# A change to a kernel

A Trainium2 kernel in raw Bass. Each change is traced through the code before it is run; then its result is given, and at the end why.

## The inputs

From the reference program:

~~~python
kernel_name = 'mk_audio_tower_d1_tok_audfeat4096_r4_b67b80'
~~~

The reference program's inputs, by name, type and shape:

~~~text
x: float32 [32, 256, 256]
L0_tok_W_proj: float32 [1024, 1024]
L0_tok_b_proj: float32 [1024]
L0_tok_ln_g: float32 [1024]
L0_tok_ln_b: float32 [1024]
L0_tok_W_wgen: float32 [1024, 40]
L0_tok_b_wgen: float32 [40]
L0_tok_W_ff: float32 [1024, 1024]
L0_tok_b_ff: float32 [1024]
L0_attn_w_qkv: float32 [1536, 1024]
L0_attn_b_qkv: float32 [1536]
L0_attn_w_o: float32 [1024, 512]
L0_attn_b_o: float32 [1024]
L0_ffn_up: float32 [16, 64, 256]
L0_ffn_down: float32 [16, 256, 64]
L0_ffn_perm: int32 [1024]
~~~

## The kernel

This version passes the check below. Parts that the changes do not touch are left out, as marked.

~~~python
import concourse.bass as bass
from concourse import mybir
from contextlib import ExitStack
BATCH, FRAMES, CHANNELS, STRIDE = 32, 256, 256, 4
SEQ = FRAMES // STRIDE
D = CHANNELS * STRIDE
TOKENS = BATCH * SEQ
P = 128
KB = D // P
N = 512
CH = TOKENS // N
TILES = N // P
TAPS, CONV_HEADS = 5, 8
LOGITS = TAPS * CONV_HEADS
PART = 512
HEAD = 64
PAIRS = PART // P
FF_HEADS, FF_IN, FF_MID = 16, 64, 256
# ... lines 19 to 23 left out
UNITS = TILES * CONV_HEADS
LINE = SEQ * UNITS
SEQ_ROWS = SEQ + TAPS - 1
BAND = P * 2192
def audio_tower(nc, x_t, w_proj, w_ff, w_gen, w_qkv_t, w_o_t, up, down, vecs, perm, *outs):
# ... lines 29 to 37 left out
    with ctx:
        base = (nc.sbuf_base + 63) // 64 * 64
        def place(name, shape, dt, at):
            return nc.alloc_sbuf_tensor_at(name, shape, dt, offset=base + at)
        def sem(name):
            return ctx.enter_context(nc.semaphore(name))
        KIB = 1024
        R1, R2, CONST = 0, 64 * KIB, 128 * KIB
        STAGE = CONST + 7 * KIB
        LNT = STAGE + 8 * KIB
        E = LNT + 10 * KIB
        ident = place("ident", [P, P], F32, CONST)
        fold = place("fold", [P, LOGITS], F32, CONST + 1792)
        mean_w = place("mean_w", [P, P], F32, CONST + 512)
        negs = place("negs", [P, SEQ], F32, CONST + 1024)
        vec = place("vec", [P, VECS], F32, CONST + 1536)
        valid = place("valid", [P, TAPS], F32, CONST + 1984)
        eps = place("eps", [P, 1], F32, CONST + 2016)
        rows = place("rows", [P, KB], I32, CONST + 2048)
        masked = place("masked", [P, SEQ], U8, CONST + 2176)
        maskf = place("maskf", [P, SEQ], F32, LNT)
        wg = place("wg", [P, KB, 2, LOGITS], F32R, CONST + 2304)
        smax = place("smax", [P, 2, TILES], F32, CONST + 4992)
        ssum = place("ssum", [P, 2, TILES], F32, CONST + 5056)
        mx5 = place("mx5", [P, UNITS], F32, CONST + 5120)
        su5 = place("su5", [P, UNITS], F32, CONST + 5248)
        lg5 = place("lg5", [P, UNITS, TAPS], F32, CONST + 5376)
        wk5 = place("wk5", [P, TAPS, UNITS], F32, CONST + 6016)
        rstd4 = place("rstd4", [P, TILES], F32, CONST + 6656)
# ... lines 67 to 76 left out
        mean3 = place("mean3", [P, N], F32, LNT + 8 * KIB)
        wp_h = place("wp_h", [P, KB, D], F32R, R1)
        wp_l = place("wp_l", [P, KB, D], F32R, R1 + 32 * KIB)
        xa_h = place("xa_h", [P, KB, N], F32R, E)
        xa_l = place("xa_l", [P, KB, N], F32R, E + 16 * KIB)
        xs = place("xs", [P, KB, N], F32, R2)
        ho = place("ho", [P, KB, N], F32, R2 + 16 * KIB)
        zero = place("zero", [P, BAND // P], F32, R2 + 48 * KIB)
        mean_t = place("mean_t", [P, N], F32, E + 52 * KIB)
        db0 = place("db0", [P, KB, N], F32, R2 + 32 * KIB)
        band0 = place("band0", [P, SEQ, UNITS], F32, R2 + 48 * KIB)
        wf_h = place("wf_h", [P, KB, D], F32R, R2)
        wf_l = place("wf_l", [P, KB, D], F32R, R2 + 32 * KIB)
        db_late = place("db_late", [P, KB, N], F32, R1)
        db_next = place("db_next", [P, KB, N], F32, R1 + 16 * KIB)
        db = [db0, db_next, db_next, db_late]
# ... lines 93 to 98 stand in the diff
        lg = place("lg", [2 * LOGITS, N], F32, E + 40 * KIB)
        mt = place("mt", [P, N], F32, E + 42 * KIB)
        rt = place("rt", [P, N], F32, E + 44 * KIB)
        res = place("res", [P, 2, N], F32, E + 46 * KIB)
        fo = [place(f"fo{i}", [P, N], F32, at)
              for i, at in enumerate((E + 50 * KIB, E + 52 * KIB, LNT + 2 * KIB, LNT + 4 * KIB))]
        sq0 = place("sq0", [P, 2, N], F32, E + 32 * KIB)
        dc = place("dc", [P, KB, N], F32, R1 + 16 * KIB)
        vv = place("vv", [P, TILES, PART], F32, R1)
        wk_h = place("wk_h", [P, KB, PART], F32R, R1 + 32 * KIB)
        wk_l = place("wk_l", [P, KB, PART], F32R, R1 + 48 * KIB)
# ... lines 110 to 116 left out
        xc_h = place("xc_h", [P, KB, N], F32R, E)
        xc_l = place("xc_l", [P, KB, N], F32R, E + 16 * KIB)
        qk = place("qk", [P, 2, N], F32, E + 32 * KIB)
        pr = place("pr", [P, 2, N // 2], F32, E + 40 * KIB)
        pt = place("pt", [P, 2, N // 2], F32, E + 44 * KIB)
        vo = place("vo", [P, N], F32, E + 52 * KIB)
# ... lines 123 to 127 left out
        vs = place("vs", [P, PAIRS, N], F32, E + 16 * KIB)
        vs0 = place("vs0", [P, PAIRS, N], F32, LNT)
        h2 = [place(f"h2_{i}", [P, KB, N], F32, E + 32 * i * KIB) for i in range(2)]
# ... lines 131 to 135 left out
        sq8 = place("sq8", [P, KB, N], F32, E + 16 * KIB)
        dd = place("dd", [P, KB, N], F32, R2 + 48 * KIB)
        mtd = [place(f"mtd{i}", [P, N], F32, at) for i, at in enumerate((E + 48 * KIB, R2 + 8 * KIB))]
        rtd = [place(f"rtd{i}", [P, N], F32, at) for i, at in enumerate((E + 50 * KIB, R2 + 10 * KIB))]
        bank = [ctx.enter_context(nc.psum_tensor(f"bank{i}", [P, N], F32)) for i in range(8)]
        LN_BANK = 6
        const_ld = sem("const_ld")
        masks_ok = sem("masks_ok")
        w_ld = [sem(f"w_ld{i}") for i in range(RAW)]
        ff_used = sem("ff_used")
        w_hi = sem("w_hi")
        w_lo_v = sem("w_lo_v")
        w_lo_g = sem("w_lo_g")
        wg_ok = sem("wg_ok")
        wg_mm, wg_cent, wg_hi, wg_lo = sem("wg_mm"), sem("wg_cent"), sem("wg_hi"), sem("wg_lo")
        zero_ok, band_zeroed = sem("zero_ok"), sem("band_zeroed")
        a_ld = [sem(f"a_ld{k}") for k in range(KB)]
        a_hi, a_lo, a_used, a_mm, a_ev = (sem(s) for s in ("a_hi", "a_lo", "a_used", "a_mm", "a_ev"))
        a_st = [sem(f"a_st{g}") for g in range(2)]
        ln_sum, ln_vac, ln_mean, ln_d, ln_sq, ln_var, ln_std, ln_rstd = (
            sem(s) for s in ("ln_sum", "ln_vac", "ln_mean", "ln_d", "ln_sq", "ln_var", "ln_std", "ln_rstd"))
        st_copied, mean_st, rstd_st, mean3_ok = sem("st_copied"), sem("mean_st"), sem("rstd_st"), sem("mean3_ok")
        b_ld, y_cent = [sem(f"b_ld{n}") for n in range(CH)], sem("y_cent")
        xh_sc, y_scaled, y_b, yr_hi, yr_lo, yr_used, lg_ev, lgt_mm = (
# ... lines 160 to 166 stand in the diff
        fo_st = [sem(f"fo_st{i}") for i in range(4)]
        c_ld, xc_sc, xc_hi, xc_lo, xc_used = (sem(s) for s in ("c_ld", "xc_sc", "xc_hi", "xc_lo", "xc_used"))
        v_mm, v_ev, qk_mm, q_ev, k_ev = (
            sem(s) for s in ("v_mm", "v_ev", "qk_mm", "q_ev", "k_ev"))
        s_mm, s_masked, s_max, s_sub, s_exp, s_sum, s_rec, s_norm = (
            sem(s) for s in ("s_mm", "s_masked", "s_max", "s_sub", "s_exp", "s_sum", "s_rec", "s_norm"))
        pt_mm, pt_ev, pv_mm, vo_ev, vo_st = (
            sem(s) for s in ("pt_mm", "pt_ev", "pv_mm", "vo_ev", "vo_st"))
        vs_ld, vs_hi, vs_lo, vs_used, o_mm, o_ev = (
            sem(s) for s in ("vs_ld", "vs_hi", "vs_lo", "vs_used", "o_mm", "o_ev"))
        o_ld = [[sem(f"o_ld{i}{g}") for g in range(2)] for i in range(2)]
        o_st = [[sem(f"o_st{i}{g}") for g in range(2)] for i in range(2)]
        d_ld, d_cent = [sem(f"d_ld{i}") for i in range(2)], sem("d_cent")
        xd_sc, up_ld = sem("xd_sc"), sem("up_ld")
        g_ld = [[sem(f"g_ld{i}{k}") for k in range(KB)] for i in range(2)]
        d_st = [sem(f"d_st{k}") for k in range(KB)]
        up_mm, gelu_ok, g_used, d_ev, dn_ld = (
            sem(s) for s in ("up_mm", "gelu_ok", "g_used", "d_ev", "dn_ld"))
        def since(e, s, c, per, k):
            if isinstance(c, int):
                if c * per + k > 0:
                    e.wait_ge(s, c * per + k)
            else:
                e.wait_ge(s, c * per + k)
# ... lines 191 to 223 left out
        U_PROJ, U_FF, U_V, U_QK, U_O, U_END = 0, 16, 32, 40, 56, 64
        lo_before = [[sum(1 for u in units[:n] if u[3] == who) for n in range(len(units) + 1)] for who in "vg"]
        def one_seq(x, s):
            return x.rearrange("p (t s q) -> p s t q", s=2, q=SEQ)[:, s]
        def cv_out(n, h, s):
            return bank[cv_banks(n, h)[s]][:, 0:N // 2].rearrange("p (t q) -> p t q", q=SEQ)
# ... lines 230 to 234 left out
        def raw_load(e, u):
# ... lines 236 to 238 left out
            elif dead == KB:
# ... lines 240 to 263 left out
        def unit_hi(act, u):
            unit_landed(act, u)
            st, h, _ = unit_views(u)
            act.activation(h, st, ACT.Copy).then_inc(w_hi, 1)
# ... lines 268 to 283 left out
        def ln_mean_pe(pe, L):
            since(pe, ln_sum, L, 7, 7)
            since(pe, ln_std, L - 1, 1, 1)
            pe.matmul(bank[LN_BANK][:, :], mean_w[:, :], acc[:, :], start=True, stop=True).then_inc(ln_mean, 1)
        def ln_center_dve(v, L, k, src, dst):
            if k == 0:
                since(v, ln_mean, L, 1, 1)
# ... lines 291 to 308 left out
        def ln_var_pe(pe, L):
            since(pe, ln_vac, L, 7, 7)
            since(pe, ln_d, L, 8, 8)
            pe.matmul(bank[LN_BANK][:, :], mean_w[:, :], vacc[:, :], start=True, stop=True).then_inc(ln_var, 1)
# ... lines 313 to 324 left out
        def stat_copy_act(act, L, S):
            since(act, mean_st, S - 1, 16, 16)
            since(act, ln_d, L - 1, 8, 8)
            since(act, ln_mean, L, 1, 1)
            act.activation(mean_t[:, :], bank[LN_BANK][:, :], ACT.Copy).then_inc(st_copied, 1)
        def stat_center(e, L, S, k, src):
# ... lines 331 to 334 left out
            elif L < 3 * CH - 2 and k >= 2:
# ... lines 336 to 342 left out
        def stat_mean_pe(pe, L, b=LN_BANK):
            since(pe, ln_sum, L, 7, 7)
            pe.matmul(bank[b][:, :], mean_w[:, :], acc[:, :], start=True, stop=True).then_inc(ln_mean, 1)
        def stat_var_pe(pe, L, S, b=LN_BANK):
            since(pe, ln_vac, L, 7, 7)
            since(pe, st_copied, S, 1, 1)
            for t in range(TILES):
                if L < CH:
                    tokens = vacc[:, t * P:(t + 1) * P]
                else:
                    tokens = vacc[:, :].rearrange("q (p t) -> q t p", t=TILES)[:, t, :]
                mm = pe.matmul(bank[b][:, t:t + 1], tokens, mean_w[:, 0:1],
                               start=True, stop=True)
            mm.then_inc(ln_var, 1)
        def stat_std_act(act, L, b=LN_BANK):
# ... lines 358 to 361 left out
            act.activation(rstd4[:, :], bank[b][:, 0:TILES], ACT.Sqrt, bias=eps[:, 0:1]).then_inc(ln_std, 1)
# ... lines 363 to 367 left out
        def _(sp):
# ... lines 369 to 380 left out
            for u in range(U_FF, U_FF + 4):
                unit_load(sp, u)
            def a_load(c):
                for k in range(KB):
                    sp.wait_ge(a_lo, (c - 1) * KB + k + 1)
                    sp.dma_start(xs[:, k, :], x_t[k * P:(k + 1) * P, c * N:(c + 1) * N]).then_inc(a_ld[k], 16)
            def stat_store(S, i):
# ... lines 388 to 390 left out
                else:
# ... lines 392 to 395 left out
                    else:
                        sp.dma_start(stat_s[S, 1].rearrange("(p t) -> p t", t=TILES), rstd4[:, :]).then_inc(rstd_st, 16)
# ... lines 398 to 401 left out
            def b_load(n):
                for g in range(2):
                    sp.wait_ge(a_st[g], 16 * (n + 1))
                if n == 1:
                    sp.wait_ge(a_mm, CH * KB)
                elif n == 2:
                    sp.wait_ge(yt_mm, KB * n)
# ... lines 409 to 416 left out
            def band_skew(n):
                sp.wait_ge(sm5, n * 8 + 8)
                sp.wait_ge(band_zeroed, 16 * min(n + 2, CH))
                for s in range(2):
                    for tap in range(TAPS):
                        at = (s * SEQ_ROWS + tap) * LINE
                        dst = band_s[n][at:at + SEQ * (LINE + UNITS)].rearrange("(q n) -> q n", q=SEQ)[:, 0:UNITS]
                        sp.dma_start(dst, wk5[s * SEQ:(s + 1) * SEQ, tap, :]).then_inc(skewed, 16)
            def band_load(n):
                sp.wait_ge(skewed, 160 * (n + 1))
                if n == 0:
                    sp.wait_ge(band_zeroed, 16 * CH)
# ... lines 429 to 435 stand in the diff
                    sp.dma_start(dst[s * SEQ:(s + 1) * SEQ, :, :],
                                 band_s[n][at:at + SEQ * LINE].rearrange("(r n) -> r n", r=SEQ))\
                      .then_inc(band_ld[n % 2], 16)
            for c in range(CH):
                if c + 1 < CH:
                    a_load(c + 1)
                    band_zero(c + 1)
                if c == CH - 1:
                    b_load(0)
                    band_load(0)
# ... lines 446 to 453 left out
            for u in range(U_FF + 4, U_FF + 12):
                unit_load(sp, u)
            for u in range(U_FF + 12, U_V):
                unit_load(sp, u)
            def res_load(c, m):
                if 8 * c + m >= 2:
                    sp.wait_ge(ff_add, 8 * c + m - 1)
                sp.dma_start(res[:, m % 2, :], h0_s[c, :, m * N:(m + 1) * N]).then_inc(res_ld[m % 2], 16)
            def ff_store(c, m):
                sp.wait_ge(ff_add, 8 * c + m + 1)
                sp.dma_start(h1_s[c, :, m * N:(m + 1) * N], fo[m % 4][:, :]).then_inc(fo_st[m % 4], 16)
            def c_load(n):
                if n == 0:
                    sp.wait_ge(yt_mm, KB * (CH - 1))
                else:
                    sp.wait_ge(xc_lo, n * KB)
                for i in range(4):
                    sp.wait_ge(fo_st[i], 16 * 2 * (n + 1))
                sp.dma_start(dc[:, :, :], h1_s[n]).then_inc(c_ld, 16)
            for c in range(CH):
# ... lines 474 to 484 stand in the diff
                            raw_load(sp, u)
                    ff_store(c, m)
                    if m == 5 and c == CH - 2:
                        c_load(0)
                    if m + 2 < KB:
                        res_load(c, m + 2)
            for u in range(U_QK + 4, U_O):
                raw_load(sp, u)
            c_load(1)
            def vs_load(c):
                if c == 0:
                    sp.wait_ge(xc_sc, 8 * CH)
                elif c == 1:
# ... lines 498 to 502 left out
            def h2_load(c):
                if c == 0:
                    sp.wait_ge(qk_mm, 8 * CH)
                elif c == 1:
# ... lines 507 to 573 left out
        def _(g):
            for t, value in ((ident, 0.0), (mean_w, 1.0 / D), (eps, EPS), (valid, 1.0), (maskf, 1.0), (negs, MASKED), (fold, 0.0)):
                g.memset(t[:, :], value).then_inc(masks_ok, 1)
            g.wait_ge(masks_ok, 7)
            g.affine_select(out=ident[:, :], in_=ident[:, :], compare_op=ALU.not_equal, fill=1.0, base=0,
                            pattern=[[-1, P]], channel_multiplier=1).then_inc(masks_ok, 1)
            for s in range(P // SEQ):
                part = slice(s * SEQ, (s + 1) * SEQ)
                g.wait_ge(masks_ok, 8 + 2 * s)
                g.affine_select(out=valid[part, :], in_=valid[part, :], compare_op=ALU.is_ge, fill=0.0,
                                base=1 - TAPS, pattern=[[1, TAPS]], channel_multiplier=1).then_inc(masks_ok, 1)
                g.wait_ge(masks_ok, 9 + 2 * s)
                g.affine_select(out=maskf[part, :], in_=maskf[part, :], compare_op=ALU.is_gt, fill=0.0,
                                base=0, pattern=[[1, SEQ]], channel_multiplier=-1).then_inc(masks_ok, 1)
            g.wait_ge(masks_ok, 12)
            g.tensor_copy(masked[:, :], maskf[:, :]).then_inc(masks_ok, 1)
            for part in range(2):
                g.wait_ge(masks_ok, 13 + part)
                g.affine_select(out=fold[:, :], in_=fold[:, :], compare_op=ALU.not_equal, fill=1.0,
                                base=-part * LOGITS, pattern=[[-1, LOGITS]], channel_multiplier=1).then_inc(masks_ok, 1)
            g.memset(zero[:, :], 0.0).then_inc(zero_ok, 1)
            def a_sum(c, ks):
                for k in ks:
                    since(g, a_ev, c, 8, k + 1)
                    stat_sum_pool(g, c, k, lambda i: ho[:, i, :])
            g.wait_ge(masks_ok, 15)
            for c in range(CH - 1):
# ... lines 601 to 608 stand in the diff
                since(g, res_ld[m % 2], c, 64, 16 * (m // 2 + 1))
                g.tensor_tensor(fo[m % 4][:, :], fo[m % 4][:, :], res[:, m % 2, :], ALU.add).then_inc(ff_add, 1)
            def c_sum(n):
                since(g, c_ld, n, 16, 16)
                ln_sum_pool(g, n + CH, lambda k: dc[:, k, :])
            for m in range(3):
                b_add(0, m)
            for k in range(1, 4):
                ln_var_add(g, CH - 1, k)
            for m in range(3, 6):
                b_add(0, m)
# ... lines 620 to 691 left out
        def _(act):
            act.dma_start(wg_raw[:, :, :], w_gen.rearrange("(k p) n -> p k n", p=P)).then_inc(wg_ok, 16)
            def a_high(c, k):
                since(act, a_ld[k], c, 16, 16)
                released(act, c - 1, k, KB, a_used, a_mm)
                act.activation(xa_h[:, k, :], xs[:, k, :], ACT.Copy).then_inc(a_hi, 1)
            for k in range(KB):
                unit_hi(act, U_PROJ + k)
                a_high(0, k)
            for k in range(KB):
                unit_hi(act, U_PROJ + KB + k)
            def a_evac(c, ms):
                for m in ms:
# ... lines 705 to 708 left out
                    act.wait_ge(a_mm, 8 * c + m + 1)
                    act.activation(ho[:, m, :], bank[m][:, :], ACT.Identity,
                                   bias=vec[:, B_PROJ + m:B_PROJ + m + 1]).then_inc(a_ev, 1)
            def y_high(n, k, src):
                since(act, yr_used, n, 8, k - 1)
                act.activation(yr_h[:, k % 2, :], src[:, k, :], ACT.Copy).then_inc(yr_hi, 1)
            def gate_logits(n):
                since(act, yr_used, n, 8, 8)
                since(act, lgt_mm, n - 1, 1, 1)
                act.activation(lg[:, :], bank[7][0:2 * LOGITS, :], ACT.Copy).then_inc(lg_ev, 1)
            def gate_exp(n):
                since(act, sm5, n, 8, 4)
                act.activation(lg5[:, :, :], lg5[:, :, :], ACT.Exp).then_inc(exp5, 1)
            def turn_evac(n, h):
                since(act, yt_mm, n, 8, h + 1)
                since(act, cv_mm, n, 8, h - 1)
                act.activation(yt[:, h % 2, :], bank[YT_BANKS[h % 2]][:, :], ACT.Copy).then_inc(yt_ev, 1)
            def conv_high(n, h):
                since(act, cv_mm, n, 8, h + 1)
                for s in range(2):
                    act.activation(one_seq(cv_h[:, h, :], s), cv_out(n, h, s), ACT.Copy).then_inc(cv_hi, 1)
# ... lines 730 to 751 left out
            def a_step(c):
                if c > 0:
                    a_stats(c - 1)
                a_evac(c, A_GROUPS[0])
                if c == 0:
                    act.wait_ge(wg_cent, 2)
                    act.activation(wg[:, :, 0, :], wgs[:, :, :], ACT.Copy).then_inc(wg_hi, 1)
                else:
                    gate_logits(c - 1)
                    stat_std_act(act, c - 1)
                    gate_exp(c - 1)
                a_evac(c, A_GROUPS[1])
# ... lines 764 to 788 stand in the diff
                act.wait_ge(ln_d, 8 * (CH - 1) + u - U_FF - 3)
                unit_hi(act, u)
            def c_squares(n, ks=range(KB)):
                for k in ks:
                    ln_square_act(act, n + CH, k, dc[:, k, :])
            def c_std(n):
                if isinstance(n, int) and n == 0:
                    last = lambda e: None
                else:
                    last = lambda e: since(e, xc_sc, n - 1, 8, 8)
                ln_std_act(act, n + CH, last)
            def xc_high(n, k):
                since(act, xc_sc, n, 8, k + 1)
                released(act, n - 1, k, KB, xc_used, qk_mm)
                act.activation(xc_h[:, k, :], dc[:, k, :], ACT.Copy).then_inc(xc_hi, 1)
            def b_step(c, ahead):
                first = c == 0
                if first:
                    act.wait_ge(ln_d, 8 * CH)
                    for k in range(KB):
                        y_base(1, k)
                        unit_hi(act, U_FF + 8 + k)
# ... lines 811 to 818 left out
                    for k in range(KB):
                        y_late(k)
                if not ahead:
                    c_squares(0)
                ff_relu(c, 0)
                ff_relu(c, 1)
                ff_relu(c, 2)
                if c == 1:
                    y_base(2, 0)
                    y_base(2, 1)
# ... lines 829 to 835 stand in the diff
                        xc_high(0, k)
                for m in range(3, 6):
                    ff_relu(c, m)
                if not ahead:
                    for k in range(4):
                        act.wait_ge(ff_used, 4 + k // 2 + 1)
                        unit_hi(act, U_V + k)
                for h in range(CONV_HEADS + 1):
                    if ahead and h < CONV_HEADS:
                        turn_evac(c + 1, h)
                    if h == CONV_HEADS:
                        ff_relu(c, 6)
                    if ahead and h > 0:
                        conv_high(c + 1, h - 1)
# ... lines 850 to 855 stand in the diff
            def c_softmax_exp(c, m):
                for j in range(2):
                    since(act, s_sub, c, 8, 2 * m + j + 1)
                    act.activation(pr[:, j, :], pr[:, j, :], ACT.Exp).then_inc(s_exp, 1)
            def c_qk(c, m):
                since(act, qk_mm, c, 8, 2 * m + 1)
                since(act, s_mm, c, 8, 2 * m)
                act.activation(qk[:, 0, :], bank[0][:, :], ACT.Identity,
                               bias=vec[:, B_Q + m:B_Q + m + 1]).then_inc(q_ev, 1)
            def c_pt(c, m, b=PT_BANK):
                since(act, pt_mm, c, PAIRS, m + 1)
                since(act, pv_mm, c, PAIRS, m)
                act.activation(pt[:, :, :], bank[b][:, :].rearrange("p (j n) -> p j n", j=2), ACT.Copy).then_inc(pt_ev, 1)
            def c_vals(c, m, banks=PV_BANK):
                since(act, pv_mm, c, PAIRS, m + 1)
                since(act, vo_st, c, 64, 16 * m)
                for s in range(2):
                    act.activation(one_seq(vo[:, :], s),
                                   bank[banks[s]][:, 0:N // 2].rearrange("p (t q) -> p t q", q=SEQ), ACT.Identity,
                                   bias=vec[:, B_V + m:B_V + m + 1]).then_inc(vo_ev, 1)
            for u in range(U_V + 4, U_O):
                unit_hi(act, u)
            def c_values(c, ts):
                for t in ts:
                    since(act, v_mm, c, 4, t + 1)
                    since(act, pv_mm, c - 1, PAIRS, PAIRS)
                    act.activation(vv[:, t, :], bank[t][:, :], ACT.Copy).then_inc(v_ev, 1)
            def vs_high(c, ks):
                for k in ks:
# ... lines 885 to 887 left out
                    act.activation(vs_h[:, k, :], src[:, k, :], ACT.Copy).then_inc(vs_hi, 1)
            c_values(0, range(TILES))
            c_qk(0, 0)
            def c_step(c, ahead):
# ... lines 892 to 895 left out
                if later:
                    c_vals(c - 1, PAIRS - 1)
                    c_values(c, range(TILES))
# ... lines 899 to 905 left out
                if not ahead:
                    for u in range(U_O, U_O + 4):
                        unit_hi(act, u)
# ... lines 909 to 920 left out
                if not ahead:
                    for u in range(U_O + 4, U_END):
                        unit_hi(act, u)
# ... lines 924 to 965 left out
        def _(v):
            def a_low(c, k):
                since(v, a_hi, c, 8, k + 1)
                v.tensor_tensor(xa_l[:, k, :], xs[:, k, :], xa_h[:, k, :].bitcast(F32),
                                ALU.subtract).then_inc(a_lo, 1)
# ... lines 971 to 987 left out
            v.wait_ge(masks_ok, 15)
            v.tensor_scalar(out=diagc[0:LOGITS, :], in0=ident[0:LOGITS, 0:LOGITS], scalar1=ccol[0:LOGITS, 0:1],
                            scalar2=None, op0=ALU.mult).then_inc(wg_cent, 1)
            v.wait_ge(wg_hi, 1)
            v.tensor_tensor(wg[:, :, 1, :], wgs[:, :, :], wg[:, :, 0, :].bitcast(F32), ALU.subtract).then_inc(wg_lo, 1)
            v.wait_ge(wg_mm, 2)
            v.tensor_scalar(out=c_bc[:, :], in0=bank[7][:, 128:128 + LOGITS], scalar1=float(D), scalar2=None,
                            op0=ALU.mult).then_inc(wg_lo, 1)
            def y_center(n, k):
                if k == 0:
                    v.wait_ge(b_ld[n], 48)
                v.tensor_tensor(db[n][:, k, :], db[n][:, k, :], mt[:, :], ALU.subtract).then_inc(y_cent, 1)
            def y_scale(n, k):
# ... lines 1001 to 1009 stand in the diff
            def y_low(n, k, src):
                since(v, yr_hi, n, 8, k + 1)
                since(v, yr_used, n, 8, k - 1)
# ... lines 1013 to 1021 stand in the diff
                    v.wait_ge(ln_rstd, n + 1)
                    v.tensor_tensor(tiled, turned, rstd4[:, :].unsqueeze(2).unsqueeze(3)
# ... lines 1024 to 1029 stand in the diff
                                .to_broadcast([P, TILES, CONV_HEADS, TAPS]), ALU.add).then_inc(sm5, 1)
                since(v, sm5, n, 8, 2)
                v.tensor_reduce(mx5[:, :], lg5[:, :, :], AX.X, ALU.max).then_inc(sm5, 1)
                since(v, sm5, n, 8, 3)
                v.tensor_tensor(lg5[:, :, :], lg5[:, :, :], mx5[:, :].unsqueeze(2).to_broadcast(per),
                                ALU.subtract).then_inc(sm5, 1)
                since(v, exp5, n, 1, 1)
                v.tensor_reduce(su5[:, :], lg5[:, :, :], AX.X, ALU.add).then_inc(sm5, 1)
                since(v, sm5, n, 8, 5)
                v.reciprocal(su5[:, :], su5[:, :]).then_inc(sm5, 1)
                turned_wk = wk5[:, :, :].rearrange("p k u -> p u k")
                v.tensor_tensor(turned_wk, lg5[:, :, :], valid[:, :].unsqueeze(1).to_broadcast(per),
                                ALU.mult).then_inc(sm5, 1)
                since(v, sm5, n, 8, 7)
                v.tensor_tensor(turned_wk, turned_wk, su5[:, :].unsqueeze(2).to_broadcast(per),
                                ALU.mult).then_inc(sm5, 1)
            def a_stats(n):
                for k in range(3):
                    y_low(n, k, ho)
                for k in range(KB):
                    stat_center(v, n, n, k, ho[:, k, :])
                    if k + 3 < KB:
                        y_low(n, k + 3, ho)
                stat_recip_dve(v, n)
                gates(n)
            for c in range(CH):
                if c > 0:
                    a_stats(c - 1)
                if c + 1 < CH:
# ... lines 1059 to 1064 stand in the diff
                    ins = v.tensor_tensor(one_seq(cv_l[:, h, :], s), cv_out(n, h, s),
# ... lines 1066 to 1071 stand in the diff
                if c == 0:
                    v.wait_ge(mean3_ok, 1)
                    v.wait_ge(a_mm, 8 * CH)
                    for k in LATE_ORDER:
                        v.tensor_tensor(db_late[:, k, :], ho[:, k, :], mean3[:, :], ALU.subtract).then_inc(ln_d, 1)
                    y_prep(1)
                if c == 1:
                    ln_rstd_dve(v, CH - 1)
                    v.wait_ge(ln_sq, 8 * CH)
                    for k in range(KB):
                        v.tensor_tensor(db_late[:, k, :], db_late[:, k, :], rstd[:, :], ALU.mult).then_inc(xh_sc, 1)
# ... lines 1083 to 1093 stand in the diff
                for k in range(KB):
                    ln_center_dve(v, n + CH, k, dc[:, k, :], dc[:, k, :])
            def c_scale_first():
                ln_rstd_dve(v, CH)
                v.wait_ge(ln_sq, 8 * CH + 8)
                for k in range(KB):
                    v.tensor_tensor(dc[:, k, :], dc[:, k, :], rstd[:, :], ALU.mult).then_inc(xc_sc, 1)
            def xc_low(n, k):
                since(v, xc_hi, n, 8, k + 1)
                since(v, xc_sc, n, 8, k + 1)
                v.tensor_tensor(xc_l[:, k, :], dc[:, k, :], xc_h[:, k, :].bitcast(F32),
# ... lines 1105 to 1110 left out
            def c_softmax_in(c, m):
                for j in range(2):
                    i = 2 * m + j + 1
                    view = bank[4 + j][:, 0:N // 2].rearrange("p (t n) -> p t n", t=TILES)
                    since(v, s_mm, c, 8, i)
                    v.memset(smax[:, j, :], 0.0)
                    v.copy_predicated(view, masked[:, :].unsqueeze(1).to_broadcast([P, TILES, SEQ]),
                                      negs[:, :].unsqueeze(1).to_broadcast([P, TILES, SEQ])).then_inc(s_masked, 1)
# ... lines 1119 to 1122 left out
                    v.tensor_tensor(pr[:, j, :].rearrange("p (t n) -> p t n", t=TILES), view,
                                    smax[:, j, :].unsqueeze(2).to_broadcast([P, TILES, SEQ]),
                                    ALU.subtract).then_inc(s_sub, 1)
            def c_softmax_out(c, m):
                for j in range(2):
                    i = 2 * m + j + 1
                    view = pr[:, j, :].rearrange("p (t n) -> p t n", t=TILES)
# ... lines 1130 to 1134 left out
                    v.tensor_tensor(view, view, ssum[:, j, :].unsqueeze(2).to_broadcast([P, TILES, SEQ]),
# ... lines 1136 to 1247 left out
        def _(pe):
            def a_group(c, g, k):
# ... lines 1250 to 1254 left out
                        since(pe, sm5, c - 1, 8, 1)
                if g == 0:
                    since(pe, a_lo, c, 8, k + 1)
                if isinstance(c, int) and c == 0 and g < 2:
                    wait_units(pe, U_PROJ + KB * g + k + 1)
                for m in ms:
                    cols = slice(m * P, (m + 1) * P)
                    mm = split3(pe, bank[m][:, :], (wp_h[:, k, cols], wp_l[:, k, cols]),
                                (xa_h[:, k, :], xa_l[:, k, :]), k == 0, k == KB - 1)
                    if k == KB - 1:
# ... lines 1265 to 1270 stand in the diff
                for k in range(KB):
                    pe.matmul(bank[7][:, 0:LOGITS], mean_w[:, :], wgs[:, k, :], start=k == 0, stop=k == KB - 1)
                for k in range(KB):
                    mm = pe.matmul(bank[7][0:LOGITS, 64:65], wg_raw[:, k, :], vec[:, LN_B + k:LN_B + k + 1],
                                   start=k == 0, stop=k == KB - 1)
                mm.then_inc(wg_mm, 1)
            def gate_bias():
                pe.wait_ge(wg_cent, 3)
                pe.matmul(bank[7][:, 128:128 + LOGITS], mean_w[0:LOGITS, :], diagc[0:LOGITS, :],
                          start=True, stop=True).then_inc(wg_mm, 1)
            def a_step(c):
                for g in range(3):
                    for k in range(KB):
                        if c == 0 and (g, k) == (2, 0):
# ... lines 1285 to 1291 stand in the diff
                            continue
                        if 0 <= KB * g + k - 2 < KB:
                            gate_block(c - 1, KB * g + k - 2)
# ... lines 1295 to 1303 stand in the diff
                if k == 0 and n < CH - 1:
                    pe.wait_ge(a_ev, 8 * (n + 1))
                if k == 0 and n == CH - 1:
                    pe.wait_ge(ff_ev, 8)
                for whole in (True, False) if k == 0 else (False, True):
                    if whole:
                        mm = pe.matmul(bank[7][0:2 * LOGITS, :], wg[:, k, :, :], yr_h[:, k % 2, :],
                                       start=k == 0, stop=k == KB - 1)
                    else:
                        mm = pe.matmul(bank[7][0:LOGITS, :], wg[:, k, 0, :], yr_l[:, k % 2, :],
                                       start=False, stop=False)
                mm.then_inc(yr_used, 1)
            def gate_turn(n):
                since(pe, lg_ev, n, 1, 1)
                for t in range(TILES):
# ... lines 1319 to 1321 left out
            def turn(n, h):
# ... lines 1323 to 1328 left out
                else:
                    pe.wait_ge(yt_ev, 8 * n + h - 1)
                y = db[n]
                for t in range(TILES):
                    mm = pe.transpose(bank[YT_BANKS[h % 2]][:, t * P:(t + 1) * P], y[:, h, t * P:(t + 1) * P],
                                      ident[:, :])
                mm.then_inc(yt_mm, 1)
            def conv(n, h):
                if n == 0:
                    pe.wait_ge(a_ev, 8 * (CH - 1) + cv_banks(n, h)[1] + 1 + (h == 0))
                    since(pe, cv_lo, n, 8, h - 1)
                elif h == 0:
                    pe.wait_ge(ff_ev, 8 * (n - 1) + CV_BANKS[0][1] + 1)
# ... lines 1342 to 1350 stand in the diff
                        col = t * P + f * SEQ
# ... lines 1352 to 1358 stand in the diff
                if g == 0:
                    since(pe, cv_lo, c, 8, k + 1)
                if isinstance(c, int) and c == 0 and g < 2:
                    wait_units(pe, U_FF + KB * g + k + 1)
                for m in ms:
                    cols = slice(m * P, (m + 1) * P)
                    mm = split3(pe, bank[m][:, :], (wf_h[:, k, cols], wf_l[:, k, cols]),
                                (cv_h[:, k, :], cv_l[:, k, :]), k == 0, k == KB - 1)
                    if k == KB - 1:
                        mm.then_inc(ff_mm, 1)
                if g == 2 and c == CH - 1 and k < KB - 1:
                    mm.then_inc(ff_used, 1)
            def b_step(c, ahead):
                LATE = CH - 1
                for i in range(2 * KB):
                    if c == 0 and i == KB:
                        pe.wait_ge(mean3_ok, 1)
# ... lines 1376 to 1393 left out
                elif ahead:
# ... lines 1395 to 1406 left out
            for h in range(CONV_HEADS):
                if h + 1 < CONV_HEADS:
                    turn(0, h + 1)
                conv(0, h)
                if h == MEAN_AFTER:
                    stat_mean_pe(pe, CH - 1, MEAN_BANK)
# ... lines 1413 to 1415 left out
            def c_values(c, ts, beside=None):
                if c == 0:
                    pe.wait_ge(ff_ev, 8 * (CH - 1) + TILES)
                elif 2 in ts:
# ... lines 1420 to 1424 left out
                for k in range(KB):
# ... lines 1426 to 1428 left out
                    if beside and k == 4:
                        beside()
# ... lines 1431 to 1436 left out
            def c_qk(c, m, beside=None):
# ... lines 1438 to 1442 left out
                elif m == 0:
# ... lines 1444 to 1446 left out
                for k in range(KB):
# ... lines 1448 to 1458 left out
                    if beside and k == 3:
                        beside()
            def c_scores(c, m):
# ... lines 1462 to 1464 left out
                halves = [slice(HEAD * j, HEAD * j + HEAD) for j in range(2)]
                for u in range(TILES // 2):
                    for s in range(2):
                        for i in range(2):
                            at = (2 * u + i) * P + s * SEQ
                            for j in range(2):
                                mm = pe.matmul(bank[4 + j][halves[i], u * P + s * SEQ:u * P + (s + 1) * SEQ],
                                               qk[halves[j], 0, at:at + SEQ], qk[halves[j], 1, at:at + SEQ],
# ... lines 1473 to 1475 left out
            def c_turn(c, m, b=PT_BANK):
                for j in range(2):
# ... lines 1478 to 1482 left out
                    for u in range(TILES // 2):
# ... lines 1484 to 1486 left out
            def c_mix(c, m, banks=PV_BANK):
# ... lines 1488 to 1490 left out
                halves = [slice(HEAD * j, HEAD * j + HEAD) for j in range(2)]
                for t in range(TILES):
                    for j in range(2):
                        col = m * P + j * HEAD
                        for s in range(2):
                            mm = pe.matmul(bank[banks[s]][halves[j], t * SEQ:(t + 1) * SEQ],
                                           vv[halves[s], t, col:col + HEAD], pt[halves[s], j, t * SEQ:(t + 1) * SEQ],
# ... lines 1498 to 1522 left out
            c_values(0, range(TILES))
# ... lines 1524 to 1568 left out
            def ff_up(c, a, blk):
# ... lines 1570 to 1573 left out
                halves = [slice(FF_IN * j, FF_IN * (j + 1)) for j in range(2)]
                for j, r in enumerate(halves):
# ... lines 1576 to 1591 left out
            for s in range(CH * KB):
                c, a = divmod(s, KB)
                if s + 1 < CH * KB:
                    for blk in range(2):
                        ff_up((s + 1) // KB, (s + 1) % KB, blk)
                for i in range(FFB):
                    ff_down(c, a, i)
                for i in range(2):
                    if s == VAR_AT[i]:
                        stat_var_pe(pe, 3 * CH - 2 + i, 2 * CH - 3 + i, FF_VAR_BANK)
                if s == VAR_AT[0]:
# ... lines 1603 to 1609 stand in the diff
SUM_SPLIT = 5
VAR_BANK = 3
# ... lines 1612 to 1617 stand in the diff
def cv_banks(n, h):
    return CV_BANKS[h % 2 if n == 0 else 0]
def kernel(**inputs):
    import numpy as np
    import concourse.bacc as bacc
    from concourse.bass_utils import run_bass_kernel_spmd
    a = {k: np.asarray(v) for k, v in inputs.items()}
    def cols(v):
        return v.reshape(-1, P).T
    arrays = {
        "x_t": a["x"].reshape(TOKENS, D).T,
# ... lines 1629 to 1651 left out
    return np.ascontiguousarray(got).reshape(BATCH, SEQ, D)
~~~

## The check

Each version is built for the chip and then run in the instruction-level simulator with its race detector on. The run must end, and the outputs must be finite and agree with the reference within bounds. A version can fail by a data race, a semaphore race, a deadlock, NaN or inf, wrong values, a read of memory that it has not written, or a refusal by the build. The simulator fills memory that was never written with NaN and refuses most reads of bytes that still belong to an earlier tile.

## Change 1, to the kernel above

~~~diff
--- before.py
+++ after.py
@@ -93,6 +93,7 @@
         cv_h = place("cv_h", [P, KB, N], F32R, R1 + 32 * KIB)
         cv_l = place("cv_l", [P, KB, N], F32R, R1 + 48 * KIB)
         yt = place("yt", [P, 2, N], F32, E)
+        ar = place("ar", [P, 2, N // 2], F32, E + 8 * KIB)
         band = place("band", [P, SEQ, UNITS], F32, E + 16 * KIB)
         yr_h = place("yr_h", [P, 2, N], F32R, E + 32 * KIB)
         yr_l = place("yr_l", [P, 2, N], F32R, E + 36 * KIB)
@@ -160,7 +161,7 @@
             sem(s) for s in ("xh_sc", "y_scaled", "y_b", "yr_hi", "yr_lo", "yr_used", "lg_ev", "lgt_mm"))
         sm5, exp5, skewed = (sem(s) for s in ("sm5", "exp5", "skewed"))
         band_ld = [sem(f"band_ld{n}") for n in range(2)]
-        yt_mm, yt_ev = sem("yt_mm"), sem("yt_ev")
+        yt_mm, yt_ev, ar_ev = sem("yt_mm"), sem("yt_ev"), sem("ar_ev")
         cv_mm, cv_hi, cv_lo, ff_mm, ff_ev, ff_add = (
             sem(s) for s in ("cv_mm", "cv_hi", "cv_lo", "ff_mm", "ff_ev", "ff_add"))
         res_ld = [sem(f"res_ld{i}") for i in range(2)]
@@ -429,7 +430,7 @@
                 elif n == 1:
                     sp.wait_ge(a_mm, CH * KB)
                 else:
-                    sp.wait_ge(cv_mm, n * KB)
+                    sp.wait_ge(ar_ev, n * KB)
                 dst = band0 if n == 0 else band
                 for s in range(2):
                     at = (s * SEQ_ROWS + TAPS - 1) * LINE
@@ -474,11 +475,11 @@
                 if c == 1:
                     b_load(2)
                     band_load(2)
+                res_load(c, 0)
+                res_load(c, 1)
                 if c == 2:
                     band_skew(3)
                     band_load(3)
-                res_load(c, 0)
-                res_load(c, 1)
                 for m in range(KB):
                     if c == CH - 1:
                         for u in {4: range(U_V, U_QK), 6: range(U_QK, U_QK + 2), 7: range(U_QK + 2, U_QK + 4)}.get(m, ()):
@@ -601,8 +602,11 @@
                 a_sum(c, range(1, KB))
                 ln_var_pool(g, c)
             a_sum(CH - 1, range(1, KB))
-            g.wait_ge(cv_mm, 8)
             for u in range(U_FF, U_V):
+                if u < U_FF + 4:
+                    g.wait_ge(yt_mm, 2 * (u - U_FF) + 2)
+                elif u == U_FF + 4:
+                    g.wait_ge(ar_ev, 8)
                 unit_lo(g, u)
             def b_add(c, m):
                 since(g, ff_ev, c, 8, m + 1)
@@ -764,25 +768,24 @@
                 for k in range(KB - 1 if c + 1 < CH else 0):
                     a_high(c + 1, k)
                 if c == CH - 1:
+                    act.wait_ge(a_lo, KB * CH)
                     for k in range(KB):
                         y_base(0, k)
+                        if k % 2 == 0:
+                            unit_hi(act, U_FF + k // 2)
                 a_evac(c, A_GROUPS[2])
                 if c + 1 < CH:
                     a_high(c + 1, KB - 1)
             act.wait_ge(const_ld, 32)
             for c in range(CH):
                 a_step(c)
-            act.wait_ge(a_lo, KB * CH)
-            for u in range(U_FF, U_FF + 4):
-                unit_hi(act, u)
             for h in range(CONV_HEADS + 1):
                 if h < CONV_HEADS:
                     turn_evac(0, h)
                 if h > 0:
                     conv_high(0, h - 1)
-                if h == MEAN_AFTER + 2:
-                    act.wait_ge(ln_mean, CH)
-                    act.activation(mean3[:, :], bank[MEAN_BANK][:, :], ACT.Copy).then_inc(mean3_ok, 1)
+            act.wait_ge(ln_mean, CH)
+            act.activation(mean3[:, :], bank[MEAN_BANK][:, :], ACT.Copy).then_inc(mean3_ok, 1)
             for i in range(2):
                 act.wait_ge(a_st[i], 16 * CH)
             for u in range(U_FF + 4, U_FF + 8):
@@ -829,7 +832,6 @@
                     gate_logits(CH - 1)
                     for k in range(2, KB):
                         y_base(2, k)
-                    gate_exp(CH - 1)
                 if not ahead:
                     c_std(0)
                     for k in range(KB):
@@ -850,6 +852,8 @@
                     if first and h < CONV_HEADS:
                         ln_square_act(act, CH - 1, h, db_late[:, LATE_ORDER[h], :])
                 ff_relu(c, 7)
+                if c == 1:
+                    gate_exp(CH - 1)
             for c in range(CH - 1):
                 b_step(c, True)
             b_step(CH - 1, False)
@@ -1001,9 +1005,11 @@
                 since(v, y_cent, n, 8, k + 1)
                 v.scalar_tensor_tensor(out=db[n][:, k, :], in0=db[n][:, k, :], scalar=vec[:, LN_G + k:LN_G + k + 1],
                                        in1=rt[:, :], op0=ALU.mult, op1=ALU.mult).then_inc(y_scaled, 1)
-            def y_prep(n):
+            def y_prep(n, beside=None):
                 y_center(n, 0)
                 for k in range(KB):
+                    if beside and k == 4:
+                        beside()
                     if k + 1 < KB:
                         y_center(n, k + 1)
                     y_scale(n, k)
@@ -1013,9 +1019,10 @@
                 v.tensor_tensor(yr_l[:, k % 2, :], src[:, k, :], yr_h[:, k % 2, :].bitcast(F32),
                                 ALU.subtract).then_inc(yr_lo, 1)
             def gates(n):
+                gates_copy(n)
+                gates_softmax(n)
+            def gates_copy(n):
                 since(v, lgt_mm, n, 1, 1)
-                since(v, skewed, n - 1, 160, 160)
-                per = [P, UNITS, TAPS]
                 tiled = lg5[:, :, :].rearrange("p (h t) k -> p t h k", t=TILES)
                 turned = bank[7][:, 0:TILES * LOGITS].rearrange("p (t h k) -> p t h k", t=TILES, h=CONV_HEADS)
                 if n < CH - 1:
@@ -1024,6 +1031,10 @@
                                     .to_broadcast([P, TILES, CONV_HEADS, TAPS]), ALU.mult).then_inc(sm5, 1)
                 else:
                     v.tensor_copy(tiled, turned).then_inc(sm5, 1)
+            def gates_softmax(n):
+                since(v, skewed, n - 1, 160, 160)
+                per = [P, UNITS, TAPS]
+                tiled = lg5[:, :, :].rearrange("p (h t) k -> p t h k", t=TILES)
                 since(v, sm5, n, 8, 1)
                 v.wait_ge(wg_lo, 2)
                 v.tensor_tensor(tiled, tiled, c_bc[:, :].rearrange("p (h k) -> p h k", k=TAPS).unsqueeze(1)
@@ -1059,6 +1070,13 @@
                     for k in range(KB):
                         a_low(c + 1, k)
             y_prep(0)
+            def band_turn(n, h):
+                if h == 0:
+                    v.wait_ge(band_ld[n % 2], 32 * (n // 2 + 1))
+                since(v, cv_mm, n, 8, h - 1)
+                b = band0 if n == 0 else band
+                v.tensor_copy(ar[:, h % 2, :].rearrange("p (t q) -> p t q", q=SEQ),
+                              b[:, :, h * TILES:(h + 1) * TILES].rearrange("p q t -> p t q")).then_inc(ar_ev, 1)
             def conv_low(n, h):
                 for s in range(2):
                     v.wait_ge(cv_hi, 16 * n + 2 * h + s + 1)
@@ -1066,6 +1084,8 @@
                                           one_seq(cv_h[:, h, :].bitcast(F32), s), ALU.subtract)
                 ins.then_inc(cv_lo, 1)
             for h in range(CONV_HEADS + 1):
+                if h < CONV_HEADS:
+                    band_turn(0, h)
                 if h > 0:
                     conv_low(0, h - 1)
             def b_step(c):
@@ -1083,11 +1103,14 @@
                         if k > 0:
                             y_low(CH - 1, k - 1, db_late)
                     y_low(CH - 1, KB - 1, db_late)
-                    y_prep(2)
-                    gates(CH - 1)
+                    y_prep(2, lambda: gates_copy(CH - 1))
                 for h in range(CONV_HEADS + 1):
+                    if h < CONV_HEADS:
+                        band_turn(c + 1, h)
                     if h > 0:
                         conv_low(c + 1, h - 1)
+                if c == 1:
+                    gates_softmax(CH - 1)
             for c in range(CH - 1):
                 b_step(c)
             def c_center(n):
@@ -1265,6 +1288,9 @@
                         mm.then_inc(a_mm, 1)
                 if g == 2 and k < KB - 1:
                     mm.then_inc(a_used, 1)
+            pe.wait_ge(masks_ok, 2)
+            for i in range(WARM):
+                pe.matmul(bank[WARM_BANK][:, 0:P], mean_w[:, :], mean_w[:, :], start=True, stop=True)
             def gate_weights():
                 pe.wait_ge(wg_ok, 16 + KB)
                 pe.wait_ge(masks_ok, 15)
@@ -1285,7 +1311,7 @@
                             pe.wait_ge(wg_lo, 2)
                         a_group(c, g, k)
                         if c == 0:
-                            if (g, k) == (1, 0):
+                            if (g, k) == (1, 2):
                                 gate_weights()
                             if (g, k) == (1, 6):
                                 gate_bias()
@@ -1295,9 +1321,9 @@
                         if (g, k) == (0, 2):
                             pe.wait_ge(a_ev, 8 * c)
                             stat_mean_pe(pe, c - 1)
-                        if (g, k) == (1, 3):
+                        if (g, k) == (1, 4):
                             stat_var_pe(pe, c - 1, c - 1)
-                        if (g, k) == (1, 4):
+                        if (g, k) == (1, 5):
                             gate_turn(c - 1)
             def gate_block(n, k):
                 since(pe, yr_lo, n, 8, k + 1)
@@ -1342,9 +1368,7 @@
                 else:
                     pe.wait_ge(cv_lo, 8 * n + h)
                 since(pe, yt_ev, n, 8, h + 1)
-                if h == 0:
-                    pe.wait_ge(band_ld[n % 2], 32 * (n // 2 + 1))
-                b = band0 if n == 0 else band
+                since(pe, ar_ev, n, 8, h + 1)
                 halves = [slice(SEQ * i, SEQ * i + SEQ) for i in range(2)]
                 for t in range(TILES):
                     for f in range(2):
@@ -1352,7 +1376,7 @@
                         for s in range(2):
                             mm = pe.matmul(bank[cv_banks(n, h)[s]][halves[f], t * SEQ:(t + 1) * SEQ],
                                            yt[halves[s], h % 2, col:col + SEQ],
-                                           b[halves[s], :, h * TILES + t], start=True, stop=True)
+                                           ar[halves[s], h % 2, t * SEQ:(t + 1) * SEQ], start=True, stop=True)
                 mm.then_inc(cv_mm, 1)
             def ff_group(c, g, k):
                 ms = A_GROUPS[g]
@@ -1603,7 +1627,7 @@
                     stat_mean_pe(pe, 3 * CH - 1)
 A_GROUPS = [(0, 1, 2), (3, 4, 5), (6, 7)]
 YT_BANKS, CV_BANKS = (0, 2), ((3, 4), (6, 7))
-MEAN_AFTER, MEAN_BANK = 3, 5
+MEAN_AFTER, MEAN_BANK = 7, 5
 LATE_ORDER = (0, 2, 4, 6, 1, 3, 5, 7)
 PT_BANK, PT_LAST = 2, 6
 PV_BANK, PV_LAST = (7, 3), (7, 0)
@@ -1612,6 +1636,7 @@
 CENTERS = ({0: (0, 1), 1: (2, 3), 2: (4, 5), 3: (6, 7)},
            {8: (0, 1), 9: (2, 3), 10: (4, 5), 11: (6, 7)})
 VAR_AT, FF_VAR_BANK = (6, 14), 7
+WARM, WARM_BANK = 12, 7
 RAW = 9
 LOW_FIRST = 6
 PREP_AFTER, GATHER_AFTER = 4, 5
~~~

### Trace

1. Hunks in order.
- `ar` placed at E+8 KiB, [P, 2, 256] fp32, 2 KiB. New semaphore `ar_ev`.
- `band_load(n>=2)` waits `ar_ev` rather than `cv_mm`.
- SP: `res_load(c, 0/1)` now precede `band_skew(3)`.
- Pool: `cv_mm >= 8` is replaced by `yt_mm` steps and `ar_ev >= 8` before `unit_lo`.
- ACT: `unit_hi(U_FF..U_FF+3)` moves among `y_base(0, k)`, and its `a_lo` wait moves too. The `mean3` copy goes after the turn loop. `gate_exp(CH-1)` goes to the end of `b_step(1)`.
- DVE: `y_prep` takes `beside`. `gates` is split into copy and softmax. `band_turn` fills `ar` and increments `ar_ev`.
- PE: 12 warm matmuls into bank 7; gate weights, variance and turn shift by a step or two; `conv` waits `ar_ev` and reads `ar` instead of `band`; `MEAN_AFTER` becomes 7.

2. Operand legality of `ar`. `band_turn` copies [P, 8, 64] from `b[:, :, h*4:(h+1)*4]` reordered as p t q; here TILES = 4 and SEQ = 64, while `ar[:, h % 2, :]` holds 256 columns. The counts are 4 x 64 on both sides, fp32, SBUF to SBUF on the Vector engine. PE reads `ar[halves[s], h % 2, t*64:(t+1)*64]`, the column f = h*4 + t of the band in the old form. The values match. (The first figure should read [P, 4, 64].)

3. Reuse of the two `ar` slots. `band_turn(n, h)` waits `cv_mm >= 8n + h - 1`. For n=0, h=2 that is 1, so conv(0,0) has finished with slot 0. For n=1, h=0 it is 7, so conv(0,6) has released slot 0; h=1 waits 8, releasing slot 1. PE waits `ar_ev >= 8n + h + 1`. The rotation closes.

4. What else lives at E+8 KiB? `xa_h` is placed at E with shape [P, 8, 512], 4 bytes: 2 KiB per k. Slice k=4 covers E+8 KiB to E+10 KiB, exactly `ar`. `yt` at E also overlays `xa_h`, but its writer waits `yt_mm`, and the transposes come after every `a_group` on PE, where the Trainium skill states that matmuls complete in program order. Does the first `ar` write have a comparable wait?

5. First trips of `band_turn`. For h=0 the lines are `v.wait_ge(band_ld[n % 2], 32 * (n // 2 + 1))`, i.e. `band_ld[0] >= 32`, and `since(v, cv_mm, 0, 8, -1)`, where c*per+k = -1, so nothing is emitted. For h=1 the sum is 0 and again nothing is emitted. Both slots are therefore written with only `band_ld[0] >= 32` beyond what DVE already passed.

6. Does `band_ld[0]` imply the last projection matmuls? `band_load(0)` waits `skewed >= 160` and `band_zeroed >= 16*CH`, both about chunk 0's weights and the zeroing stores. Only the n == 1 branch has `sp.wait_ge(a_mm, CH * KB)`. SP issues `b_load(0)` and `band_load(0)` at c = 3 right after the earlier iterations, before anything of its own for chunk 3. `b_load(0)` asks `a_st[g] >= 16`, the first chunk's stores; its `a_mm` wait is for n == 1 only.

7. Does DVE learn it through its own queue? Before `band_turn(0, 0)` come `a_stats(2)` and `y_prep(0)`. `a_stats(2)` waits on `yr_used` and, in `gates(2)`, on `lgt_mm >= 3`. PE issues gate block (2, k) at KB*g+k-2, so the last is at (1, 1), and `gate_turn(2)` after `a_group(3, 1, 5)`. The exp of `gates(2)` comes from ACT between its first and second evacuation groups of a_step(3). `y_center(0, 0)` waits `b_ld[0] >= 48`; `y_scale` waits only `y_cent`. None reaches `a_group(3, 2, 4)`. The hidden interior of `stat_center` and `stat_recip_dve` concerns statistics of chunk 2, whose last PE part is at (1, 4).

8. The other side: `a_group(3, 2, 4)` runs `split3` on `xa_h[:, 4, :]` for m = 6, 7. That read has no wait that involves DVE's `ar` write, and PE does not wait on `ar_ev` until `conv(0, 0)`. ACT's `y_base(0, k)` sits before `a_evac(c, A_GROUPS[2])`, so y_prep(0) is meant to run beside group 2. A DVE write of E+8..E+10 KiB and a PE read of the same bytes are unordered; if the write lands first, output columns 6 and 7 of chunk 3 use band weights as activations.

9. Remaining places: staging of feed-forward weights. `wf_h[:, 0:4, :]` covers R2..R2+16 KiB, over `xs`; the moved `a_lo >= 32` closes DVE reads and, since `a_low` waits `a_hi`, ACT's own reads too. `wf_l[:, u, :]` covers `db0` slices 2u and 2u+1, closed by `yt_mm >= 2u+2`. `wf_l[:, 4:6, :]`, which units 4 and 5 are the first to write, covers `band0`, whose only reader is now the DVE copy, closed by `ar_ev >= 8`.

10. Deadlock check on the last chunk. `gates_copy(3)` inside `y_prep(2)` at k=4 needs `lgt_mm`, fed by `gate_logits(3)`. ACT before it asks only `y_base(2, 0..1)`, whose scales precede k=4. `y_base(2, 2..7)` follows `gate_logits`, so no circle is visible. `gates_softmax(3)` and `gate_exp(3)` both end b_step(1), and SP's `band_skew(3)` comes at c=2 after two residual loads that need `ff_add` up to 16, from chunk 1. This closes.

11. Warm matmuls read `mean_w`, the second Pool memset. `masks_ok >= 2` follows two increments of one FIFO queue, `ident` then `mean_w`. Bank 7 is next written by PE itself. Closed.

12. Weighing: every other moved wait found a closing line. The `ar` write over `xa_h[:, 4, :]` has none, for h=0 and h=1 of chunk 0. The missing order exists on every schedule, so the race detector is expected to report it, before any wrong value is compared. The forecast is a data race.

Verdict before the run: it fails with a data race (chance of passing: 12 in 100).

### Result

The version failed with a data race.

~~~text
RaceCondition: Single-core race (core 0)
WRITE(ar_95) without proper synchronization with prior op READ(xa_h_80) which is PE instruction #854, but this WRITE is only synchronized with PE instructions through #806.
Prior Instruction I-6319 :  PE Matmult out=[dt.float32@bank7_set:[[512, 128], [1, 512]]] in=[dt.float32r@xa_h_80_set+2048:[[4096, 128], [1, 512]], dt.float32r@wp_l_79_set+4992:[[8192, 128], [1, 128]]] start_tensor_calc=False stop_tensor_calc=False tile_size=(128, 128) tile_position=(0, 0)  update:S[a_used]++1
Current Instruction I-3869 : DVE TensorCopy wait:S[band_ld0]>=32 out=[dt.float32@ar_95_set:[[512, 128], [1, 256]]] in=[dt.float32@band0_87_set:[[2048, 128], [1, 4], [32, 64]]]  update:S[ar_ev]++1
~~~

## Trying a fix

Steps 4 to 8 found it: the write of `ar_95` waits only for `band_ld0` >= 32, and Vector knows PE only through #806. PE #854, writing bank7 and raising `a_used`, reads `xa_h_80` at +2048 elements, which is slice 4. A repair must supply `a_mm` >= 32 before `band_turn(0, 0)`; once in queue order covers both slots.

~~~diff
--- before.py
+++ after.py
@@ -1071,4 +1071,5 @@
                         a_low(c + 1, k)
             y_prep(0)
+            v.wait_ge(a_mm, CH * KB)
             def band_turn(n, h):
                 if h == 0:
~~~

The last of 32 `a_mm` increments follows every projection matmul, so both first `ar` writes come after the reads of `xa_h`. No circle is visible: `a_low` of chunk 3, `gates(2)` and `y_prep(0)` precede the wait on Vector, and group 2 asks nothing later of it. The same wait already stands in `b_step(0)`. The remaining risk is a second race behind the first, among the moved waits of the weight units or the split gates. Chance of passing: 82 in 100.

The patched version passed the check.

The pass confirms that the missing order was that of the first `ar` writes after the last PE reads of `xa_h[:, 4, :]`, and that no second fault stood behind it in the simulator; the patched version was not run on a chip. The try's "must supply `a_mm` >= 32" is too strict: that count is sufficient, but `a_used` >= 26, which the reported matmul itself raises (seven per chunk for three chunks, then the fifth of chunk 3), would also order the writes. That group 2 asks nothing later of Vector rests in part on lines left out of `a_group`; the run that ended bears it out. The patch cures the fault. It gives up the overlap of the first `ar` copies with the tail of group 2, k = 5 to 7, whose reads miss those bytes. The printed lines show no second place to mend, and the moved waits were not tested alone.

## Why change 1 failed

The rule: a write over old bytes must be ordered after their last reader; where that reader is on another engine, the writing engine needs a wait that follows it, directly or through a chain of waits. For h = 0 and h = 1 of chunk 0 the slot-reuse wait emits nothing. Before the change PE read `band0` itself, behind its own projection matmuls. The Trainium skill's TensorE page states that matmuls complete in program order, so the last `a_mm` increment covers them. A chip could be harmed: its architecture page calls unsynced concurrent access a real hazard.

The trace in hindsight. Steps 4 to 8 decided it. Step 6 is loose in "before anything of its own for chunk 3": SP issued `a_load(3)` at c = 2, though its waits ask only for `a_lo` of chunk 2. Step 10 is false in "ACT before it asks only `y_base(2, 0..1)`": `ff_relu(c, 0)`, `ff_relu(c, 1)` and `ff_relu(c, 2)` also precede `gate_logits(CH - 1)`. Step 12 is false in "every other moved wait found a closing line": the moved `mean3` copy with `MEAN_AFTER` 7, and the `ar_ev` wait in `band_load`, were never traced after step 1. Step 7 sets aside left-out interiors of the statistics helpers; the message's #806 settles that doubt. The patched version settles, for the simulator, the deadlock and weight-staging doubts of steps 9 and 10.

To carry over. When a read moves from PE to a copy on another engine into a new buffer placed over older data, check that the copying engine's own waits, directly or through a chain, follow the last PE read of those bytes, because PE's own program order does not cover the write, and check the first trips, where slot-reuse waits emit nothing.
